# A change to a kernel

A Trainium2 kernel in raw Bass. Each change is traced through the code before it is run; then its result is given, and at the end why.

## The inputs

The reference program's inputs, by name, type and shape:

~~~text
L0_attn_x: float32 [4, 1024, 128]
L0_attn_Wq: float32 [128, 128]
L0_attn_bq: float32 [128]
L0_attn_Wk: float32 [128, 128]
L0_attn_bk: float32 [128]
L0_attn_Wv: float32 [128, 128]
L0_attn_bv: float32 [128]
L0_attn_Wo: float32 [128, 128]
L0_attn_bo: float32 [128]
L0_ffn_centroids: float32 [8, 128]
L0_ffn_ln_g: float32 [8, 128]
L0_ffn_ln_b: float32 [8, 128]
L0_ffn_W1: float32 [8, 128, 512]
L0_ffn_b1: float32 [8, 512]
L0_ffn_W2: float32 [8, 512, 128]
L0_ffn_b2: float32 [8, 128]
L1_attn_Wq: float32 [128, 1024]
L1_attn_Wk: float32 [128, 1024]
L1_attn_Wv: float32 [128, 1024]
L1_attn_Wproj: float32 [1024, 128]
L1_attn_q_rms_w: float32 [64]
L1_attn_k_rms_w: float32 [64]
L1_attn_omega: float32 [16]
L1_attn_u: float32 [16, 64]
L1_ffn_w1_w: float32 [512, 128]
L1_ffn_w1_s: float32 [512]
L1_ffn_w2_w: float32 [512, 128]
L1_ffn_w2_s: float32 [512]
L1_ffn_h1_w: float32 [512, 512]
L1_ffn_h1_s: float32 [512]
L1_ffn_h2_w: float32 [512, 512]
L1_ffn_h2_s: float32 [512]
L1_ffn_w3_w: float32 [128, 512]
L1_ffn_w3_s: float32 [128]
~~~

## The kernel

This version passes the check below. Parts that the changes do not touch are left out, as marked.

~~~python
from contextlib import ExitStack
from itertools import chain
import numpy as np
import concourse.bass as bass
from concourse import mybir
from concourse.alu_op_type import AluOpType as ALU
ACT = mybir.ActivationFunctionType
AX = mybir.AxisListType
F32 = mybir.dt.float32
F32R = mybir.dt.float32r
BF16 = mybir.dt.bfloat16
P = 128
BANK = 512
CHUNK = 512
TILES = CHUNK // P
EPS = 1e-5
POS = 64
MAXROW = 68
MASKED = -1e30
class Lane:
    def __init__(self, nc, engine, name, per):
        self.sem, self.engine, self.per, self.base, self.n = nc.alloc_semaphore(name), engine, per, per, 0
        if per:
            engine.sem_inc(self.sem, per)
    def begin(self, it):
        self.base, self.n = it * self.per + self.per, 0
    def did(self, instruction, k=1):
        instruction.then_inc(self.sem, k)
        self.n += k
        return self.n
    def need(self, engine, number):
        if not (isinstance(self.base, int) and self.base + number == 0):
            engine.wait_ge(self.sem, self.base + number)
def settle(*lanes):
    found, said = [x.n for x in lanes], [x.per for x in lanes]
    assert found == said, (found, said)
def interleave(main, side, n_main, n_side):
    given, left = 0.0, 0
    for n, _ in enumerate(main):
        given += n_side / n_main
        while left < given and next(side, "end") != "end":
            left += 1
        if left < given:
            left = given
    for _ in side:
        pass
def barrier(nc):
    nc.all_engine_barrier()
def sbuf(nc, ctx, name, shape, dt=F32):
    return ctx.enter_context(nc.sbuf_tensor(name, shape, dt))
def attention(nc, ps, const, tag, qh, ql, kh, kl, extra, v_of, y_of, groups, heads, seq):
    NB = 4
    W = seq
    IT = seq // P
    HC = seq // BANK
    two = ql is not None and heads == 2
    wide = P // heads
    R = 4 * heads if heads > 2 else 12
    units = [(c, j) for c in range(HC) for j in range((c + 1) * BANK // P)]
    U = len(units) * heads
    assert U % R == 0 and HC == 2 and groups % NB == 0
    RING = 3
    rows = [(t, j0) for t in range(IT) for j0 in range(0, (t + 1) * P, BANK)]
    CH = len(rows) * heads
    assert CH % RING == 0 and U % RING == 0
    n_load = len(qh) + len(kh) + 1 + len(extra) + (len(ql) + len(kl) if two else 0)
    with ExitStack() as ctx:
        QA = [sbuf(nc, ctx, f"{tag}QA{b}", [P, heads, W], F32R) for b in range(NB)]
        KA = [sbuf(nc, ctx, f"{tag}KA{b}", [P, heads, W], F32R) for b in range(NB)]
        QB = [sbuf(nc, ctx, f"{tag}QB{b}", [P, heads, W], F32R) for b in range(NB)] if two else None
        KB = [sbuf(nc, ctx, f"{tag}KB{b}", [P, heads, W], F32R) for b in range(NB)] if two else None
        V = [sbuf(nc, ctx, f"{tag}V{b}", [P, IT, P]) for b in range(NB)]
# ... lines 73 to 83 left out
        O = ps[:, 6, :]
        D = ps[:, 7, :]
        ld = [nc.alloc_semaphore(f"{tag}_loaded{b}") for b in range(NB)]
        s1_full = nc.alloc_semaphore(f"{tag}_s1_full")
        s1_free = nc.alloc_semaphore(f"{tag}_s1_free")
        mx_done = nc.alloc_semaphore(f"{tag}_mx_done")
        t_full = nc.alloc_semaphore(f"{tag}_t_full")
        neg_full = nc.alloc_semaphore(f"{tag}_neg_full")
        row_full = [nc.alloc_semaphore(f"{tag}_row_full{b}") for b in range(NB)]
        s2_full = nc.alloc_semaphore(f"{tag}_s2_full")
        p_full = nc.alloc_semaphore(f"{tag}_p_full")
        p_free = nc.alloc_semaphore(f"{tag}_p_free")
        d_copied = nc.alloc_semaphore(f"{tag}_d_copied")
        d_turned = nc.alloc_semaphore(f"{tag}_d_turned")
        r_full = nc.alloc_semaphore(f"{tag}_r_full")
        rb_full = nc.alloc_semaphore(f"{tag}_rb_full")
        rb_copied = nc.alloc_semaphore(f"{tag}_rb_copied")
        o_done = nc.alloc_semaphore(f"{tag}_o_done")
        stored = [nc.alloc_semaphore(f"{tag}_stored{c}") for c in range(HC)]
        setup, zeroed = nc.alloc_semaphore(f"{tag}_setup"), nc.alloc_semaphore(f"{tag}_zeroed")
# ... lines 104 to 107 left out
        for c in range(HC):
            nc.vector.sem_inc(stored[c], 16)
        def load(g, b, first=True, second=True):
            parts = []
            if first:
                parts += [(QA, r, s) for r, s in qh] + [(KA, r, s) for r, s in kh]
                if two:
                    parts += [(QB, r, s) for r, s in ql] + [(KB, r, s) for r, s in kl]
            if second:
                parts += [(KA if k else QA, r, s) for k, r, s in extra]
            for buf, (r0, r1), src in parts:
                nc.sync.dma_start(buf[b][r0:r1, :, :].bitcast(F32), src(g)).then_inc(ld[b], 16)
            if first:
                nc.sync.dma_start(V[b][:, :, :], v_of(g)).then_inc(ld[b], 16)
        def loaded(engine, r, b):
            engine.wait_ge(ld[b], (r + 1) * 16 * n_load)
# ... lines 124 to 141 left out
        def turn_maxima(g, b):
            nc.vector.wait_ge(s1_free, (g + 1) * CH + RING)
            upper = mx[:, :, IT // 2:IT]
            nc.vector.tensor_tensor(upper, upper, mx2[:, :, :], ALU.max).then_inc(mx_done, 1)
            nc.tensor.wait_ge(mx_done, g + 1)
            nc.tensor.transpose(S1[0][0:heads * IT, 0:P], mx[:, :, :].rearrange("p h t -> p (h t)"), const["ident"][:, :]).then_inc(t_full, 1)
            nc.vector.wait_ge(t_full, g + 1)
            nc.vector.tensor_scalar(negT[:, b, :], S1[0][0:heads * IT, 0:P], -1.0, None, ALU.mult).then_inc(neg_full, 1)
            nc.sync.wait_ge(neg_full, g + 2)
            nc.sync.dma_start(QA[b][MAXROW:MAXROW + 1, :, :].bitcast(F32), negT[:, b, :].bitcast(F32)).then_inc(row_full[b], 16)
# ... lines 152 to 195 left out
        def copy_den(g, c):
            done = sum(1 for x in units if x[0] <= c) * heads
            nc.scalar.wait_ge(p_free, g * U + done + R)
            if two:
                nc.scalar.activation(den[:, 0:256], D[:, 0:256], ACT.Copy).then_inc(d_copied, 1)
            else:
                nc.scalar.activation(den[:, :], O, ACT.Copy).then_inc(d_copied, 1)
        def turn_den(g, c):
# ... lines 204 to 213 left out
            nc.vector.wait_ge(r_full, (g * HC + c) * 2 + 1)
            nc.vector.tensor_copy(recw[:, :, :], rec[:, :].unsqueeze(2).to_broadcast([P, TILES * heads, wide])).then_inc(r_full, 1)
        def spread(g, c):
            nc.tensor.wait_ge(r_full, (g * HC + c) * 2 + 2)
            for t in range(TILES):
                lhs = recw[:, t * heads:(t + 1) * heads, :].rearrange("p h w -> p (h w)")
                last = nc.tensor.matmul(D[:, t * P:(t + 1) * P], lhs, const["ident"][:, :], start=True, stop=True)
            last.then_inc(rb_full, 1)
            nc.scalar.wait_ge(rb_full, g * HC + c + 1)
            nc.scalar.activation(recb[:, :], D, ACT.Copy).then_inc(rb_copied, 1)
        def normalise(g, c):
            nc.vector.wait_ge(rb_copied, g * HC + c + 1)
            nc.vector.wait_ge(stored[c], (g + 1) * 16)
            nc.vector.tensor_tensor(oT[:, c, :], O, recb[:, :], ALU.mult).then_inc(o_done, 1)
            nc.sync.wait_ge(o_done, g * HC + c + 2)
            nc.sync.dma_start(y_of(g, c), oT[:, c, :]).then_inc(stored[c], 16)
        def step(g, r, b, r2, b2, ahead):
            todo = [(h, t, j0) for h in range(heads) for t, j0 in rows] if ahead else []
            total, given = len(todo), [0]
            weight = [0.0]
            every = len(units) * heads + 10
            def fill(w):
                weight[0] += w
                while todo and given[0] < total * weight[0] / every:
                    maxima(g + 2, r2, b2, *todo.pop(0))
                    given[0] += 1
            def exps(u):
                for h in range(heads):
                    exponentials(g, r, b, u, h)
                    fill(1)
            seam = sum(1 for x in units if x[0] == 0)
            for u in range(len(units)):
                exps(u)
                if u == seam:
                    values(g, b, u - 1)
                    copy_den(g, 0)
                elif u == seam + 1:
                    turn_den(g, 0)
                elif u == seam + 2:
                    spread(g, 0)
                    normalise(g, 0)
                elif u == seam + 3:
                    for x in range(seam, u):
                        values(g, b, x)
                elif u:
                    values(g, b, u - 1)
            fill(1)
            values(g, b, len(units) - 1)
            copy_den(g, 1)
            fill(3)
            turn_den(g, 1)
            fill(3)
            spread(g, 1)
            fill(every)
            normalise(g, 1)
            if ahead:
                turn_maxima(g + 2, b2)
        def load_when_free(g, b):
            nc.sync.wait_ge(p_free, (g - NB + 1) * U + R)
            load(g, b)
# ... lines 274 to 287 left out
        for engine in (nc.sync, nc.tensor):
# ... lines 289 to 311 left out
        barrier(nc)
def layernorm(nc, V, A, x, out, stats, mv, rstd, eps, spare, after):
    V.need(nc.vector, after)
    for t in range(TILES):
        V.did(nc.vector.bn_stats(stats[:, t, :], x[:, t, :]))
    V.need(nc.vector, V.n)
    nc.vector.memset(spare[:, 0:1], 0.0)
    for t in range(TILES):
        V.did(nc.vector.bn_aggr(mv[:, t, :], stats[:, t, :]))
    V.need(nc.scalar, V.n)
    A.did(nc.scalar.activation(rstd[:, :], mv[:, :, 1], ACT.Sqrt, bias=eps[:, 0:1]))
    A.need(nc.vector, A.n)
    V.did(nc.vector.reciprocal(rstd[:, :], rstd[:, :]))
    V.need(nc.vector, V.n)
    for t in range(TILES):
        V.did(nc.vector.tensor_scalar(out[:, t, :], x[:, t, :], mv[:, t, 0:1], rstd[:, t:t + 1],
                                      ALU.subtract, ALU.mult))
    return V.n
def turn(nc, T, A, src, bank, dst, ident):
    for t in range(TILES):
        last = nc.tensor.transpose(bank[:, t * P:(t + 1) * P], src[:, t, :], ident)
    n = T.did(last)
    T.need(nc.scalar, n)
    return A.did(nc.scalar.activation(dst[:, :], bank, ACT.Copy))
def project0(nc, ps, const, ins, scr, tokens, heads):
    scale = float(1.0 / np.sqrt(np.float32(P // heads)))
    PER = {"T": 7, "V": 8, "A": 3}
    with ExitStack() as ctx:
# ... lines 340 to 343 left out
        xT = sbuf(nc, ctx, "p0xT", [P, CHUNK])
# ... lines 345 to 348 left out
        w_in, x_in, out = (nc.alloc_semaphore(f"p0_{s}") for s in ("w_in", "x_in", "out"))
        T, V, A = Lane(nc, nc.tensor, "p0_T", PER["T"]), Lane(nc, nc.vector, "p0_V", PER["V"]), Lane(nc, nc.scalar, "p0_A", PER["A"])
# ... lines 351 to 356 left out
        with nc.Fori(0, tokens // CHUNK) as it:
            for lane in (T, V, A):
                lane.begin(it)
            T.need(nc.sync, 0)
            nc.sync.dma_start(x[:, :, :], ins["x"][bass.ds(it * CHUNK, CHUNK), :].rearrange("(t p) d -> p t d", p=P)).then_inc(x_in, 16)
            nc.tensor.wait_ge(x_in, it * 16 + 16)
            V.need(nc.tensor, 0)
            A.need(nc.tensor, 0)
# ... lines 365 to 368 left out
            v_at = [T.did(nc.tensor.matmul(ps[:, 3 + t, :], xT[:, t * P:(t + 1) * P], wv[:, :], start=True, stop=True))
                    for t in range(TILES)]
            nc.vector.wait_ge(out, it * 16 * 5 + 16 * 5)
            T.need(nc.vector, k_at)
            V.did(nc.vector.tensor_scalar(full[:, 0, :], ps[:, 1, :], bq[:, 0:1], scale, ALU.add, ALU.mult))
# ... lines 374 to 385 left out
            at = bass.ds(it * CHUNK, CHUNK)
            nc.sync.dma_start(scr["v0"][at, :].rearrange("(t p) n -> p t n", p=P), v[:, :, :]).then_inc(out, 16)
            for n, name in enumerate(("q0", "k0")):
                nc.sync.dma_start(scr[name][0, :, at], high[:, n, :].bitcast(F32)).then_inc(out, 16)
                nc.sync.dma_start(scr[name][1, :, at], low[:, n, :].bitcast(F32)).then_inc(out, 16)
        settle(T, V, A)
        nc.sync.wait_ge(out, 16 * 5 * (tokens // CHUNK + 1))
        barrier(nc)
def middle(nc, ps, const, ins, scr, tokens, experts, hidden, heads, dim):
    PER = {"T": 77, "V": 142, "A": 79}
    KC = 4
    FC = hidden // P
    HD = heads * dim
    PAIRS = HD // P
    with ExitStack() as ctx:
# ... lines 401 to 404 left out
        w1 = sbuf(nc, ctx, "mw1", [P, experts, hidden])
        b1 = sbuf(nc, ctx, "mb1", [P, experts, FC])
        w2 = sbuf(nc, ctx, "mw2", [P, experts, FC, P])
# ... lines 408 to 412 left out
        G = sbuf(nc, ctx, "mG", [P, heads])
        om, om1, slopes = (sbuf(nc, ctx, f"m{n}", [P, heads]) for n in ("om", "om1", "slopes"))
        iota = sbuf(nc, ctx, "miota", [P, TILES, experts])
        eps, spare = sbuf(nc, ctx, "meps", [P, 1]), sbuf(nc, ctx, "mspare", [P, 1])
# ... lines 417 to 419 left out
        x1n, xn, accn, acc, x2 = (sbuf(nc, ctx, f"m{n}", [P, TILES, P]) for n in ("x1", "xn", "accn", "acc", "x2"))
        xT, x1T, xnTn, xnT = (sbuf(nc, ctx, f"m{n}", [P, CHUNK]) for n in ("xT", "x1T", "xnTn", "xnT"))
        xe = sbuf(nc, ctx, "mxe", [P, 2, CHUNK])
        stats, mv, rstd = sbuf(nc, ctx, "mst", [P, TILES, 6]), sbuf(nc, ctx, "mmv", [P, TILES, 2]), sbuf(nc, ctx, "mrs", [P, TILES])
# ... lines 424 to 435 left out
        sem = lambda n: nc.alloc_semaphore(f"m_{n}")
        w_in, c_in, j_in = sem("w_in"), sem("c_in"), sem("j_in")
        out_x, out_g, out_v, out_qk = sem("out_x"), sem("out_g"), sem("out_v"), sem("out_qk")
        s0, s1 = sem("setup_v"), sem("setup_a")
# ... lines 440 to 452 left out
        def dve(ins_):
            dv[0] += 1
            ins_.then_inc(s0, 1)
            nc.vector.wait_ge(s0, dv[0])
        def act(ins_):
            ac[0] += 1
            nc.vector.wait_ge(s1, ac[0])
            return ins_
# ... lines 461 to 464 left out
        dve(nc.vector.tensor_reduce(us[:, :], usq[:, :], axis=AX.X, op=ALU.add))
        nc.scalar.wait_ge(s0, dv[0])
        nc.scalar.activation(us[:, :], us[:, :], ACT.Sqrt).then_inc(s1, 1)
        nc.vector.wait_ge(s1, 1)
        dve(nc.vector.tensor_scalar(us[:, :], us[:, :], 1e-6, None, ALU.max))
        dve(nc.vector.reciprocal(us[:, :], us[:, :]))
        dve(nc.vector.scalar_tensor_tensor(usq[:, :], u[:, :], us[:, 0:1], kw[:, :], ALU.mult, ALU.mult))
        nc.sync.wait_ge(s0, dv[0])
        nc.sync.dma_start(scr["ku"], usq[:, :]).then_inc(w_in, 16)
        nc.sync.wait_ge(w_in, n_w + 16)
        nc.sync.dma_start(sq[:, 0:HD], scr["ku"].rearrange("h d -> (h d)").partition_broadcast(P)).then_inc(w_in, 16)
        nc.vector.wait_ge(w_in, n_w + 32)
        dve(nc.vector.tensor_tensor(sq[:, 0:HD], sq[:, 0:HD], wk[:, :], ALU.mult))
        dve(nc.vector.tensor_reduce(G[:, :], sq[:, 0:HD].rearrange("p (h d) -> p h d", d=dim), axis=AX.X, op=ALU.add))
        dve(nc.vector.tensor_scalar(G[:, :], G[:, :], float(1.0 / np.sqrt(dim)), None, ALU.mult))
        dve(nc.vector.scalar_tensor_tensor(om1[:, :], om[:, :], -1.0, om[:, :], ALU.mult, ALU.max))
        nc.scalar.wait_ge(s0, dv[0])
        nc.scalar.activation(om1[:, :], om1[:, :], ACT.Exp, scale=-1.0).then_inc(s1, 1)
        nc.scalar.wait_ge(s1, 2)
        nc.scalar.activation(om1[:, :], om1[:, :], ACT.Ln, bias=1.0).then_inc(s1, 1)
        nc.vector.wait_ge(s1, 3)
        dve(nc.vector.scalar_tensor_tensor(om[:, :], om[:, :], 0.0, om1[:, :], ALU.max, ALU.add))
        dve(nc.vector.tensor_tensor(om[:, :], om[:, :], slopes[:, :], ALU.mult))
        nc.tensor.wait_ge(s0, dv[0])
        nc.scalar.wait_ge(s0, dv[0])
        ident = const["ident"][:, :]
        steps = tokens // CHUNK
# ... lines 492 to 494 left out
        nc.sync.sem_inc(out_qk, 64)
        def tiled(view):
            return view.rearrange("p (t d) -> p t d", d=P)
        def load(c, T, V, A):
            at = bass.ds(c * CHUNK, CHUNK)
            for lane in (T, V, A):
                lane.need(nc.sync, lane.n)
            nc.sync.dma_start(y[:, :, :], scr["y0"][:, at].rearrange("(k p) n -> p k n", p=P)).then_inc(c_in, 16)
            nc.sync.dma_start(x[:, :, :], ins["x"][at, :].rearrange("(t p) d -> p t d", p=P)).then_inc(c_in, 16)
        def before(c, T, V, A):
            V.need(nc.tensor, V.n)
            A.need(nc.tensor, A.n)
            nc.tensor.wait_ge(c_in, c * 32 + 32)
            nc.vector.wait_ge(c_in, c * 32 + 32)
            for t in range(TILES):
                for k in range(KC):
                    last = nc.tensor.matmul(ps[:, 4, t * P:(t + 1) * P], y[:, k, t * P:(t + 1) * P], wo[:, k, :],
                                            start=k == 0, stop=k == KC - 1)
                if t < TILES - 1:
                    yield
            pr = T.did(last)
            T.need(nc.vector, pr)
            V.did(nc.vector.tensor_tensor(r1[:, :, :], tiled(ps[:, 4, :]), x[:, :, :], ALU.add))
            V.need(nc.vector, V.n)
            V.did(nc.vector.tensor_tensor(r1[:, :, :], r1[:, :, :], bo[:, :].unsqueeze(1).to_broadcast([P, TILES, P]), ALU.add))
            n1 = layernorm(nc, V, A, r1, x1n, stats, mv, rstd, eps, spare, V.n)
            yield
            V.need(nc.tensor, n1)
            a = turn(nc, T, A, x1n, ps[:, 5, :], x1T, ident)
            n = layernorm(nc, V, A, x1n, xn, stats, mv, rstd, eps, spare, n1)
            yield
            A.need(nc.tensor, a)
            for t in range(TILES):
                last = nc.tensor.matmul(ps[:, 6, t * experts:(t + 1) * experts], x1T[:, t * P:(t + 1) * P], cent[:, :],
                                        start=True, stop=True)
            lg = T.did(last)
            V.need(nc.tensor, n)
            turn(nc, T, A, xn, ps[:, 7, :], xnTn, ident)
            T.need(nc.vector, lg)
            logits = ps[:, 6, 0:TILES * experts].rearrange("p (t e) -> p t e", e=experts)
            per_tile = [P, TILES, experts]
            V.did(nc.vector.tensor_reduce(top[:, :], logits, axis=AX.X, op=ALU.max))
            V.need(nc.vector, V.n)
            V.did(nc.vector.tensor_tensor(eq[:, :, :], logits, top[:, :].unsqueeze(2).to_broadcast(per_tile), ALU.is_equal))
            V.need(nc.vector, V.n)
            V.did(nc.vector.tensor_tensor(eq[:, :, :], eq[:, :, :], iota[:, :, :], ALU.mult))
            V.need(nc.vector, V.n)
            V.did(nc.vector.tensor_reduce(top[:, :], eq[:, :, :], axis=AX.X, op=ALU.min))
            V.need(nc.vector, V.n)
            o = V.did(nc.vector.tensor_tensor(ohn[:, :, :], iota[:, :, :], top[:, :].unsqueeze(2).to_broadcast(per_tile), ALU.is_equal))
            yield
            V.need(nc.tensor, o)
            for t in range(TILES):
                last = nc.tensor.transpose(ps[0:experts, 4, t * P:(t + 1) * P], ohn[:, t, :], ident)
            T.did(last)
            T.need(nc.scalar, T.n)
            oa = A.did(nc.scalar.activation(ohT[:, :], ps[0:experts, 4, :], ACT.Copy))
            yield
            A.need(nc.tensor, oa)
            for t in range(TILES):
                last = nc.tensor.matmul(ps[:, 5, t * P:(t + 1) * P], ohT[:, t * P:(t + 1) * P], b2[:, :], start=True, stop=True)
            T.did(last)
            T.need(nc.vector, T.n)
            V.did(nc.vector.scalar_tensor_tensor(accn[:, :, :], x1n[:, :, :], 2.0, tiled(ps[:, 5, :]), ALU.mult, ALU.add))
            yield
        def moe(T, V, A):
            xe_at, up_at, h_at, h_read, y_at = {}, {}, {}, {}, {}
            ring, acc_at = [], V.n
            def scaled(e):
                if e >= 2:
                    T.need(nc.vector, up_at[e - 2])
                xe_at[e] = V.did(nc.vector.tensor_scalar(xe[:, e % 2, :], xnT[:, :], gT[:, e:e + 1], bT[:, e:e + 1], ALU.mult, ALU.add))
            V.need(nc.vector, V.n)
            scaled(0)
            for e in range(experts + 1):
# ... lines 570 to 583 left out
                if e:
# ... lines 585 to 599 left out
                    yield
        def handover(T, V, A):
            A.need(nc.vector, A.n)
            T.need(nc.vector, T.n)
            V.need(nc.vector, V.n)
            V.did(nc.vector.tensor_copy(acc[:, :, :], accn[:, :, :]))
            V.did(nc.vector.tensor_copy(oh[:, :, :], ohn[:, :, :]))
            V.did(nc.vector.tensor_copy(xnT[:, :], xnTn[:, :]))
        def ending(c, T, V, A):
            nc.vector.wait_ge(out_x, c * 16 + 16)
            n2 = layernorm(nc, V, A, acc, x2, stats, mv, rstd, eps, spare, V.n)
            V.need(nc.sync, n2)
            nc.sync.dma_start(scr["x2"][bass.ds(c * CHUNK, CHUNK), :].rearrange("(t p) d -> p t d", p=P), x2[:, :, :]).then_inc(out_x, 16)
            V.need(nc.tensor, n2)
            A.need(nc.tensor, A.n)
            a = turn(nc, T, A, x2, ps[:, 2, :], xT, ident)
            A.need(nc.tensor, a)
        def after(c, T, V, A):
            at = bass.ds(c * CHUNK, CHUNK)
            V.need(nc.sync, V.n)
            nc.sync.dma_start(jpos[:, :], ins["jpos"][bass.ds(c, 1), :, :].rearrange("a p t -> (a p) t")).then_inc(j_in, 16)
            V.need(nc.tensor, V.n)
            A.need(nc.tensor, A.n)
# ... lines 623 to 629 left out
            def multiply(k):
# ... lines 631 to 641 left out
                if kind == 2:
                    nc.scalar.wait_ge(out_v, c * 16 * TILES + (t + 1) * 16)
                    vc = A.did(nc.scalar.activation(v[:, :], pair, ACT.Copy))
                    A.need(nc.sync, vc)
                    nc.sync.dma_start(scr["v1"][at, :][t * P:(t + 1) * P, :], v[:, :]).then_inc(out_v, 16)
                    out_at[k] = A, vc
                    return
# ... lines 649 to 719 left out
            nc.vector.wait_ge(j_in, c * 16 + 16)
            V.did(nc.vector.tensor_tensor(gj[:, :, :], g[:, :, :], jpos[:, :].unsqueeze(2).to_broadcast([P, TILES, heads]), ALU.mult))
            V.did(nc.vector.tensor_copy(aug[:, :, 0, :], g[:, :, :]))
            V.need(nc.vector, V.n)
# ... lines 724 to 726 left out
            ag = V.did(nc.vector.tensor_tensor(aug[:, :, 3, :], gj[:, :, :], aug[:, :, 2, :].bitcast(F32), ALU.subtract))
            yield
            V.need(nc.tensor, ag)
            for t in range(TILES):
                last = nc.tensor.transpose(ps[:, 6, t * P:(t + 1) * P],
                                           aug[:, t, :, :].rearrange("p a h -> p (a h)").bitcast(F32), ident)
            tr = T.did(last)
            T.need(nc.scalar, tr)
            nc.scalar.wait_ge(out_g, c * 16 + 16)
            at_ = A.did(nc.scalar.activation(augT[:, :], ps[0:4 * heads, 6, :], ACT.Copy))
            A.need(nc.sync, at_)
            nc.sync.dma_start(scr["g1"][:, at], augT[:, :]).then_inc(out_g, 16)
            yield
        def step(c, T, V, A, last_post, next_pre):
            if next_pre:
                load(c + 1, T, V, A)
            side = chain(*([after(c - 1, T, V, A)] if last_post else []), *([before(c + 1, T, V, A)] if next_pre else []))
            interleave(moe(T, V, A), side, MOE_YIELDS, (AFTER_YIELDS if last_post else 0) + (BEFORE_YIELDS if next_pre else 0))
            ending(c, T, V, A)
            if next_pre:
                handover(T, V, A)
        MOE_YIELDS, AFTER_YIELDS, BEFORE_YIELDS = 8 * experts, 39, 8
        lanes = lambda tag, t, v, a: (Lane(nc, nc.tensor, f"m{tag}_T", t), Lane(nc, nc.vector, f"m{tag}_V", v), Lane(nc, nc.scalar, f"m{tag}_A", a))
        first = lanes("f", 0, 0, 0)
        load(0, *first)
        for _ in before(0, *first):
            pass
        handover(*first)
        step(0, *first, False, True)
        barrier(nc)
        T, V, A = lanes("l", PER["T"], PER["V"], PER["A"])
        with nc.Fori(1, steps - 1) as it:
            for lane in (T, V, A):
                lane.begin(it - 1)
            for e in (nc.sync, nc.tensor, nc.vector, nc.scalar):
                for lane in (T, V, A):
                    if lane.engine is not e:
                        lane.need(e, 0)
            step(it, T, V, A, True, True)
        settle(T, V, A)
        barrier(nc)
        final_lanes = lanes("e", 0, 0, 0)
        step(steps - 1, *final_lanes, True, False)
        for _ in after(steps - 1, *final_lanes):
            pass
        nc.sync.wait_ge(out_x, 16 * (steps + 1))
        nc.sync.wait_ge(out_g, 16 * (steps + 1))
        nc.sync.wait_ge(out_v, 16 * (steps * TILES + 1))
        nc.sync.wait_ge(out_qk, 64 * (steps * TILES + 1))
        barrier(nc)
def final(nc, ps, const, ins, scr, result, tokens, hidden, kc):
    PER = {"T": 15, "V": 33, "A": 15}
    FC = hidden // P
    with ExitStack() as ctx:
        wp = sbuf(nc, ctx, "fwp", [P, kc, P])
        w1, w2 = sbuf(nc, ctx, "fw1", [P, hidden]), sbuf(nc, ctx, "fw2", [P, hidden])
        h1, h2 = sbuf(nc, ctx, "fh1", [P, FC, hidden]), sbuf(nc, ctx, "fh2", [P, FC, hidden])
        w3, s3 = sbuf(nc, ctx, "fw3", [P, FC, P]), sbuf(nc, ctx, "fs3", [P, P])
        sc = sbuf(nc, ctx, "fsc", [P, 4, FC])
        eps, spare = sbuf(nc, ctx, "feps", [P, 1]), sbuf(nc, ctx, "fspare", [P, 1])
        y, x = sbuf(nc, ctx, "fy", [P, kc, CHUNK]), sbuf(nc, ctx, "fx", [P, TILES, P])
        r, x3, res = (sbuf(nc, ctx, f"f{n}", [P, TILES, P]) for n in ("r", "x3", "res"))
        xT = sbuf(nc, ctx, "fxT", [P, CHUNK])
        ha, hb, hc, hd = (sbuf(nc, ctx, f"f{n}", [P, FC, CHUNK]) for n in ("ha", "hb", "hc", "hd"))
        stats, mv, rstd = sbuf(nc, ctx, "fst", [P, TILES, 6]), sbuf(nc, ctx, "fmv", [P, TILES, 2]), sbuf(nc, ctx, "frs", [P, TILES])
        w_in, c_in, out, s0 = (nc.alloc_semaphore(f"f_{n}") for n in ("w_in", "c_in", "out", "s0"))
        weights = [(wp[:, :, :], ins["wproj"]), (w1[:, :], ins["fw1"]), (w2[:, :], ins["fw2"]), (h1[:, :, :], ins["fh1"]),
                   (h2[:, :, :], ins["fh2"]), (w3[:, :, :], ins["fw3"]), (s3[:, :], ins["fs3"].partition_broadcast(P)),
                   (sc[:, :, :], ins["fsc"])]
        for d, s in weights:
            nc.sync.dma_start(d, s).then_inc(w_in, 16)
        nc.vector.memset(eps[:, :], EPS).then_inc(s0, 1)
        nc.scalar.wait_ge(s0, 1)
        for e in (nc.tensor, nc.vector, nc.scalar):
            e.wait_ge(w_in, 16 * len(weights))
        T, V, A = Lane(nc, nc.tensor, "f_T", PER["T"]), Lane(nc, nc.vector, "f_V", PER["V"]), Lane(nc, nc.scalar, "f_A", PER["A"])
        nc.sync.sem_inc(out, 16)
        ident = const["ident"][:, :]
        with nc.Fori(0, tokens // CHUNK) as it:
            for lane in (T, V, A):
                lane.begin(it)
            at = bass.ds(it * CHUNK, CHUNK)
            for e in (nc.sync, nc.tensor, nc.vector, nc.scalar):
                for lane in (T, V, A):
                    if lane.engine is not e:
                        lane.need(e, 0)
            nc.sync.dma_start(y[:, :, :], scr["y1"][:, at].rearrange("(k p) n -> p k n", p=P)).then_inc(c_in, 16)
            nc.sync.dma_start(x[:, :, :], scr["x2"][at, :].rearrange("(t p) d -> p t d", p=P)).then_inc(c_in, 16)
            nc.tensor.wait_ge(c_in, it * 32 + 32)
            nc.vector.wait_ge(c_in, it * 32 + 32)
            for t in range(TILES):
                for k in range(kc):
                    last = nc.tensor.matmul(ps[:, 0, t * P:(t + 1) * P], y[:, k, t * P:(t + 1) * P], wp[:, k, :],
                                            start=k == 0, stop=k == kc - 1)
            T.did(last)
            T.need(nc.vector, T.n)
            V.did(nc.vector.tensor_tensor(r[:, :, :], ps[:, 0, :].rearrange("p (t d) -> p t d", d=P), x[:, :, :], ALU.add))
            n3 = layernorm(nc, V, A, r, x3, stats, mv, rstd, eps, spare, V.n)
            V.need(nc.tensor, n3)
            a = turn(nc, T, A, x3, ps[:, 1, :], xT, ident)
            A.need(nc.tensor, a)
            for f in range(FC):
                nc.tensor.matmul(ps[:, f, :], w1[:, f * P:(f + 1) * P], xT[:, :], start=True, stop=True)
                n = T.did(nc.tensor.matmul(ps[:, 4 + f, :], w2[:, f * P:(f + 1) * P], xT[:, :], start=True, stop=True))
                T.need(nc.scalar, n)
                m = A.did(nc.scalar.activation(ha[:, f, :], ps[:, f, :], ACT.Silu, scale=sc[:, 0, f:f + 1]))
                A.need(nc.vector, m)
                V.did(nc.vector.scalar_tensor_tensor(hb[:, f, :], ps[:, 4 + f, :], sc[:, 1, f:f + 1], ha[:, f, :], ALU.mult, ALU.mult))
            V.need(nc.tensor, V.n)
            for w, src, dst, b0, row in ((h1, hb, hc, 0, 2), (h2, hc, hd, 4, 3)):
                for o in range(FC):
                    for k in range(FC):
                        last = nc.tensor.matmul(ps[:, b0 + o, :], w[:, k, o * P:(o + 1) * P], src[:, k, :], start=k == 0, stop=k == FC - 1)
                    T.did(last)
                    T.need(nc.scalar, T.n)
                    A.did(nc.scalar.activation(dst[:, o, :], ps[:, b0 + o, :], ACT.Gelu, scale=sc[:, row, o:o + 1]))
                A.need(nc.tensor, A.n)
            for t in range(TILES):
                for k in range(FC):
                    last = nc.tensor.matmul(ps[:, 0, t * P:(t + 1) * P], hd[:, k, t * P:(t + 1) * P], w3[:, k, :], start=k == 0, stop=k == FC - 1)
            T.did(last)
            T.need(nc.vector, T.n)
            V.did(nc.vector.tensor_tensor(r[:, :, :], ps[:, 0, :].rearrange("p (t d) -> p t d", d=P),
                                          s3[:, :].unsqueeze(1).to_broadcast([P, TILES, P]), ALU.mult))
            V.need(nc.vector, V.n)
            V.did(nc.vector.tensor_tensor(r[:, :, :], r[:, :, :], x3[:, :, :], ALU.add))
            nc.vector.wait_ge(out, it * 16 + 16)
            n4 = layernorm(nc, V, A, r, res, stats, mv, rstd, eps, spare, V.n)
            V.need(nc.sync, n4)
            nc.sync.dma_start(result[at, :].rearrange("(t p) d -> p t d", p=P), res[:, :, :]).then_inc(out, 16)
        settle(T, V, A)
        nc.sync.wait_ge(out, 16 * (tokens // CHUNK + 1))
def build(nc, ins, result, B, S, upto=5):
    tokens = B * S
    H0, H1, DIM1 = 16, 16, 64
    D0 = P // H0
    ps = nc.alloc_psum_tensor("ps", [P, 8, BANK], F32)
    def scratch(name, shape):
        return nc.dram_tensor(name, shape, F32, kind="Internal").ap()
    scr = {"q0": scratch("s_q0", [2, P, tokens]), "k0": scratch("s_k0", [2, P, tokens]), "v0": scratch("s_v0", [tokens, 512]),
           "y0": scratch("s_y0", [512, tokens]), "x2": scratch("s_x2", [tokens, P]), "ku": scratch("s_ku", [H1, DIM1]),
           "q1": scratch("s_q1", [2, H1 * DIM1, tokens]), "k1": scratch("s_k1", [2, H1 * DIM1, tokens]),
           "v1": scratch("s_v1", [tokens, H1 * DIM1]), "g1": scratch("s_g1", [4 * H1, tokens]),
           "y1": scratch("s_y1", [H1 * DIM1, tokens]), "zero": scratch("s_zero", [4 * S])}
    with ExitStack() as ctx:
        const = {n: sbuf(nc, ctx, f"c_{n}", s, d) for n, s, d in (
            ("ident", [P, P], F32), ("identb", [P, P], BF16), ("mask_ij", [P, P], BF16), ("mask_ji", [P, P], BF16),
            ("ones", [P, 32], F32), ("pick0", [P, 4], F32), ("pick1", [P, 4], F32))}
        c_in, c_set = nc.alloc_semaphore("c_in"), nc.alloc_semaphore("c_set")
        with ExitStack() as tmp:
            mask, zero = sbuf(nc, tmp, "c_mask", [P, 2, P]), sbuf(nc, tmp, "c_zero", [1, 4 * S])
            for d, s in ((const["ident"][:, :], ins["ident"]), (mask[:, :, :], ins["mask"]), (const["pick0"][:, :], ins["pick0"]),
                         (const["pick1"][:, :], ins["pick1"])):
                nc.sync.dma_start(d, s).then_inc(c_in, 16)
            nc.vector.wait_ge(c_in, 64)
            nc.vector.tensor_copy(const["identb"][:, :], const["ident"][:, :]).then_inc(c_set, 1)
            nc.vector.tensor_copy(const["mask_ij"][:, :], mask[:, 0, :]).then_inc(c_set, 1)
            nc.vector.tensor_copy(const["mask_ji"][:, :], mask[:, 1, :]).then_inc(c_set, 1)
            nc.vector.memset(const["ones"][:, :], 1.0).then_inc(c_set, 1)
            nc.vector.memset(zero[:, :], 0.0).then_inc(c_set, 1)
            nc.sync.wait_ge(c_set, 5)
            nc.sync.dma_start(scr["zero"].rearrange("(a n) -> a n", a=1), zero[:, :]).then_inc(c_in, 16)
            nc.sync.wait_ge(c_in, 80)
            barrier(nc)
        if upto >= 1:
            project0(nc, ps, const, ins, scr, tokens, H0)
        const["zeros"] = scr["zero"].rearrange("(h n) -> h n", n=S)[0:2, :]
        def batch(g, per):
            return g // per, g % per
        def head_rows(src, part, per, heads, dim):
            def of(g):
                b, m = batch(g, per)
                return src[part, bass.ds(m * (heads * dim), heads * dim), bass.ds(b * S, S)].rearrange("(h d) i -> d h i", d=dim)
            return of
        def values_of(src, per):
            def of(g):
                b, m = batch(g, per)
                return src[bass.ds(b * S, S), bass.ds(m * P, P)].rearrange("(t p) n -> p t n", p=P)
            return of
        def out_of(dst, per):
            def of(g, c):
                b, m = batch(g, per)
                return dst[bass.ds(m * P, P), bass.ds(b * S + c * BANK, BANK)]
            return of
        def zeros_for(heads):
            return lambda g: scr["zero"].rearrange("(a h n) -> a h n", a=1, n=S)[:, 0:heads, :]
        if upto >= 2:
            with ExitStack() as pos:
                p_in = nc.alloc_semaphore("a0_p_in")
# ... lines 916 to 930 left out
        if upto >= 4:
            with ExitStack() as pos:
                p_in = nc.alloc_semaphore("a1_p_in")
# ... lines 934 to 942 left out
                def slopes_of(g):
                    b, m = batch(g, per)
                    return scr["g1"].rearrange("(a h) n -> a h n", a=4)[:, bass.ds(m * 2, 2), bass.ds(b * S, S)]
# ... lines 946 to 951 left out
def layout(a):
    f = np.float32
    x = a["L0_attn_x"]
    B, S, _ = x.shape
    E, _, F = a["L0_ffn_W1"].shape
    C = np.ascontiguousarray
# ... lines 958 to 999 left out
    o["jpos"] = C(np.tile(pos, B).reshape(B * S // CHUNK, TILES, P).transpose(0, 2, 1))
    o["slopes"] = np.array([2.0 ** (-(n + 1) / 2) for n in range(16)], f)
    o["iota"] = np.tile(np.arange(E, dtype=f) - E, (TILES, 1))
# ... lines 1003 to 1008 left out
def kernel(**inputs):
    import concourse.bacc as bacc
    from concourse.bass_utils import run_bass_kernel_spmd
    arrays, B, S = layout({k: np.asarray(v) for k, v in inputs.items()})
    nc = bacc.Bacc("TRN2", target_bir_lowering=False, num_devices=1)
    given, ins = {}, {}
    for name, a in arrays.items():
        given[f"in_{name}"] = np.ascontiguousarray(a)
        ins[name] = nc.dram_tensor(f"in_{name}", a.shape, mybir.dt.from_np(a.dtype), kind="ExternalInput").ap()
    result = nc.dram_tensor("out_0", (B * S, P), F32, kind="ExternalOutput").ap()
# ... lines 1019 to 1022 left out
~~~

## The check

Each version is built for the chip and then run in the instruction-level simulator with its race detector on. The run must end, and the outputs must be finite and agree with the reference within bounds. A version can fail by a data race, a semaphore race, a deadlock, NaN or inf, wrong values, a read of memory that it has not written, or a refusal by the build. The simulator fills memory that was never written with NaN and refuses most reads of bytes that still belong to an earlier tile. The race detector takes semaphore waits and drains, with what follows from them, as order. Queue order serves between TensorE's matmuls and transposes, except in the row-tile case below; on another engine it does not order a compute instruction's write after an earlier compute instruction's read, whatever the distance. It also counts as data races, when nothing orders them, two engines on one PSUM bank and 32-partition quadrant, reads included; two matmuls from different row tiles of one tiling mode into one bank and quadrant; and two Pool instructions in which different Q7 cores both read or both write the same 16 partitions, the cores being counted from each operand's start partition. A wait on an engine's compute instruction covers its earlier compute instructions. Most reads of SBUF or PSUM bytes last written under another tensor's name are refused, padding included.

## Change 1, to the kernel above

~~~diff
--- before.py
+++ after.py
@@ -775,7 +775,7 @@
         nc.sync.wait_ge(out_qk, 64 * (steps * TILES + 1))
         barrier(nc)
 def final(nc, ps, const, ins, scr, result, tokens, hidden, kc):
-    PER = {"T": 15, "V": 33, "A": 15}
+    PER = {"T": 19, "V": 36, "A": 15}
     FC = hidden // P
     with ExitStack() as ctx:
         wp = sbuf(nc, ctx, "fwp", [P, kc, P])
@@ -785,8 +785,8 @@
         sc = sbuf(nc, ctx, "fsc", [P, 4, FC])
         eps, spare = sbuf(nc, ctx, "feps", [P, 1]), sbuf(nc, ctx, "fspare", [P, 1])
         y, x = sbuf(nc, ctx, "fy", [P, kc, CHUNK]), sbuf(nc, ctx, "fx", [P, TILES, P])
-        r, x3, res = (sbuf(nc, ctx, f"f{n}", [P, TILES, P]) for n in ("r", "x3", "res"))
-        xT = sbuf(nc, ctx, "fxT", [P, CHUNK])
+        r, x3n, x3, x3l, res = (sbuf(nc, ctx, f"f{n}", [P, TILES, P]) for n in ("r", "x3n", "x3", "x3l", "res"))
+        xT, xTn = sbuf(nc, ctx, "fxT", [P, CHUNK]), sbuf(nc, ctx, "fxTn", [P, CHUNK])
         ha, hb, hc, hd = (sbuf(nc, ctx, f"f{n}", [P, FC, CHUNK]) for n in ("ha", "hb", "hc", "hd"))
         stats, mv, rstd = sbuf(nc, ctx, "fst", [P, TILES, 6]), sbuf(nc, ctx, "fmv", [P, TILES, 2]), sbuf(nc, ctx, "frs", [P, TILES])
         w_in, c_in, out, s0 = (nc.alloc_semaphore(f"f_{n}") for n in ("w_in", "c_in", "out", "s0"))
@@ -799,63 +799,134 @@
         nc.scalar.wait_ge(s0, 1)
         for e in (nc.tensor, nc.vector, nc.scalar):
             e.wait_ge(w_in, 16 * len(weights))
-        T, V, A = Lane(nc, nc.tensor, "f_T", PER["T"]), Lane(nc, nc.vector, "f_V", PER["V"]), Lane(nc, nc.scalar, "f_A", PER["A"])
         nc.sync.sem_inc(out, 16)
         ident = const["ident"][:, :]
-        with nc.Fori(0, tokens // CHUNK) as it:
+        steps = tokens // CHUNK
+        def tiled(view):
+            return view.rearrange("p (t d) -> p t d", d=P)
+        def load(c, T, V, A):
+            at = bass.ds(c * CHUNK, CHUNK)
             for lane in (T, V, A):
-                lane.begin(it)
-            at = bass.ds(it * CHUNK, CHUNK)
+                lane.need(nc.sync, lane.n)
+            nc.sync.dma_start(y[:, :, :], scr["y1"][:, at].rearrange("(k p) n -> p k n", p=P)).then_inc(c_in, 16)
+            nc.sync.dma_start(x[:, :, :], scr["x2"][at, :].rearrange("(t p) d -> p t d", p=P)).then_inc(c_in, 16)
+        def before(c, T, V, A):
+            V.need(nc.tensor, V.n)
+            A.need(nc.tensor, A.n)
+            nc.tensor.wait_ge(c_in, c * 32 + 32)
+            nc.vector.wait_ge(c_in, c * 32 + 32)
+            for t in range(TILES):
+                for k in range(kc):
+                    last = nc.tensor.matmul(ps[:, 6, t * P:(t + 1) * P], y[:, k, t * P:(t + 1) * P], wp[:, k, :],
+                                            start=k == 0, stop=k == kc - 1)
+                if t < TILES - 1:
+                    yield
+            pr = T.did(last)
+            T.need(nc.vector, pr)
+            V.did(nc.vector.tensor_tensor(r[:, :, :], tiled(ps[:, 6, :]), x[:, :, :], ALU.add))
+            n3 = layernorm(nc, V, A, r, x3n, stats, mv, rstd, eps, spare, V.n)
+            yield
+            yield
+            V.need(nc.tensor, n3)
+            turn(nc, T, A, x3n, ps[:, 7, :], xTn, ident)
+            yield
+        def network(T, V, A):
+            ring = []
+            def bank():
+                if len(ring) >= 4:
+                    lane, n = ring[-4]
+                    lane.need(nc.tensor, n)
+                return ps[:, len(ring) % 4, :]
+            V.need(nc.tensor, V.n)
+            A.need(nc.tensor, A.n)
+            for f in range(FC):
+                b = bank()
+                n = T.did(nc.tensor.matmul(b, w1[:, f * P:(f + 1) * P], xT[:, :], start=True, stop=True))
+                T.need(nc.scalar, n)
+                m = A.did(nc.scalar.activation(ha[:, f, :], b, ACT.Silu, scale=sc[:, 0, f:f + 1]))
+                ring.append((A, m))
+                yield
+                b = bank()
+                n = T.did(nc.tensor.matmul(b, w2[:, f * P:(f + 1) * P], xT[:, :], start=True, stop=True))
+                T.need(nc.vector, n)
+                A.need(nc.vector, m)
+                ring.append((V, V.did(nc.vector.scalar_tensor_tensor(hb[:, f, :], b, sc[:, 1, f:f + 1], ha[:, f, :], ALU.mult, ALU.mult))))
+                yield
+            for w, src, dst, row in ((h1, hb, hc, 2), (h2, hc, hd, 3)):
+                made = ring[-1]
+                for o in range(FC):
+                    b = bank()
+                    for k in range(FC):
+                        if o == 0:
+                            lane, n = ring[2 * k + 1] if row == 2 else ring[2 * FC + k]
+                            lane.need(nc.tensor, n)
+                        last = nc.tensor.matmul(b, w[:, k, o * P:(o + 1) * P], src[:, k, :], start=k == 0, stop=k == FC - 1)
+                        if k % 2 and k < FC - 1:
+                            yield
+                    n = T.did(last)
+                    T.need(nc.scalar, n)
+                    ring.append((A, A.did(nc.scalar.activation(dst[:, o, :], b, ACT.Gelu, scale=sc[:, row, o:o + 1]))))
+                    yield
+        def handover(T, V, A):
+            for lane in (A, T, V):
+                lane.need(nc.vector, lane.n)
+            V.did(nc.vector.tensor_copy(x3l[:, :, :], x3[:, :, :]))
+            V.need(nc.vector, V.n)
+            V.did(nc.vector.tensor_copy(x3[:, :, :], x3n[:, :, :]))
+            V.did(nc.vector.tensor_copy(xT[:, :], xTn[:, :]))
+        def after(c, T, V, A):
+            V.need(nc.tensor, V.n)
+            A.need(nc.tensor, A.n)
+            for t in range(TILES):
+                for k in range(FC):
+                    last = nc.tensor.matmul(ps[:, 5, t * P:(t + 1) * P], hd[:, k, t * P:(t + 1) * P], w3[:, k, :], start=k == 0, stop=k == FC - 1)
+                if t % 2 and t < TILES - 1:
+                    yield
+            pr = T.did(last)
+            yield
+            T.need(nc.vector, pr)
+            V.need(nc.vector, V.n)
+            V.did(nc.vector.tensor_tensor(r[:, :, :], tiled(ps[:, 5, :]), s3[:, :].unsqueeze(1).to_broadcast([P, TILES, P]), ALU.mult))
+            V.need(nc.vector, V.n)
+            V.did(nc.vector.tensor_tensor(r[:, :, :], r[:, :, :], x3l[:, :, :], ALU.add))
+            nc.vector.wait_ge(out, c * 16 + 16)
+            n4 = layernorm(nc, V, A, r, res, stats, mv, rstd, eps, spare, V.n)
+            V.need(nc.sync, n4)
+            nc.sync.dma_start(result[bass.ds(c * CHUNK, CHUNK), :].rearrange("(t p) d -> p t d", p=P), res[:, :, :]).then_inc(out, 16)
+            yield
+        def step(c, T, V, A, last_post, next_pre):
+            if next_pre:
+                load(c + 1, T, V, A)
+            side = chain(*([after(c - 1, T, V, A)] if last_post else []), *([before(c + 1, T, V, A)] if next_pre else []))
+            interleave(network(T, V, A), side, NETWORK_YIELDS, (AFTER_YIELDS if last_post else 0) + (BEFORE_YIELDS if next_pre else 0) + 1)
+            handover(T, V, A)
+        NETWORK_YIELDS, AFTER_YIELDS, BEFORE_YIELDS = 2 * FC + 4 * FC, 3, 6
+        lanes = lambda tag, t, v, a: (Lane(nc, nc.tensor, f"f{tag}_T", t), Lane(nc, nc.vector, f"f{tag}_V", v), Lane(nc, nc.scalar, f"f{tag}_A", a))
+        nc.vector.memset(x3[:, :, :], 0.0).then_inc(s0, 1)
+        nc.vector.wait_ge(s0, 2)
+        first = lanes("f", 0, 0, 0)
+        load(0, *first)
+        for _ in before(0, *first):
+            pass
+        handover(*first)
+        step(0, *first, False, True)
+        barrier(nc)
+        T, V, A = lanes("l", PER["T"], PER["V"], PER["A"])
+        with nc.Fori(1, steps - 1) as it:
+            for lane in (T, V, A):
+                lane.begin(it - 1)
             for e in (nc.sync, nc.tensor, nc.vector, nc.scalar):
                 for lane in (T, V, A):
                     if lane.engine is not e:
                         lane.need(e, 0)
-            nc.sync.dma_start(y[:, :, :], scr["y1"][:, at].rearrange("(k p) n -> p k n", p=P)).then_inc(c_in, 16)
-            nc.sync.dma_start(x[:, :, :], scr["x2"][at, :].rearrange("(t p) d -> p t d", p=P)).then_inc(c_in, 16)
-            nc.tensor.wait_ge(c_in, it * 32 + 32)
-            nc.vector.wait_ge(c_in, it * 32 + 32)
-            for t in range(TILES):
-                for k in range(kc):
-                    last = nc.tensor.matmul(ps[:, 0, t * P:(t + 1) * P], y[:, k, t * P:(t + 1) * P], wp[:, k, :],
-                                            start=k == 0, stop=k == kc - 1)
-            T.did(last)
-            T.need(nc.vector, T.n)
-            V.did(nc.vector.tensor_tensor(r[:, :, :], ps[:, 0, :].rearrange("p (t d) -> p t d", d=P), x[:, :, :], ALU.add))
-            n3 = layernorm(nc, V, A, r, x3, stats, mv, rstd, eps, spare, V.n)
-            V.need(nc.tensor, n3)
-            a = turn(nc, T, A, x3, ps[:, 1, :], xT, ident)
-            A.need(nc.tensor, a)
-            for f in range(FC):
-                nc.tensor.matmul(ps[:, f, :], w1[:, f * P:(f + 1) * P], xT[:, :], start=True, stop=True)
-                n = T.did(nc.tensor.matmul(ps[:, 4 + f, :], w2[:, f * P:(f + 1) * P], xT[:, :], start=True, stop=True))
-                T.need(nc.scalar, n)
-                m = A.did(nc.scalar.activation(ha[:, f, :], ps[:, f, :], ACT.Silu, scale=sc[:, 0, f:f + 1]))
-                A.need(nc.vector, m)
-                V.did(nc.vector.scalar_tensor_tensor(hb[:, f, :], ps[:, 4 + f, :], sc[:, 1, f:f + 1], ha[:, f, :], ALU.mult, ALU.mult))
-            V.need(nc.tensor, V.n)
-            for w, src, dst, b0, row in ((h1, hb, hc, 0, 2), (h2, hc, hd, 4, 3)):
-                for o in range(FC):
-                    for k in range(FC):
-                        last = nc.tensor.matmul(ps[:, b0 + o, :], w[:, k, o * P:(o + 1) * P], src[:, k, :], start=k == 0, stop=k == FC - 1)
-                    T.did(last)
-                    T.need(nc.scalar, T.n)
-                    A.did(nc.scalar.activation(dst[:, o, :], ps[:, b0 + o, :], ACT.Gelu, scale=sc[:, row, o:o + 1]))
-                A.need(nc.tensor, A.n)
-            for t in range(TILES):
-                for k in range(FC):
-                    last = nc.tensor.matmul(ps[:, 0, t * P:(t + 1) * P], hd[:, k, t * P:(t + 1) * P], w3[:, k, :], start=k == 0, stop=k == FC - 1)
-            T.did(last)
-            T.need(nc.vector, T.n)
-            V.did(nc.vector.tensor_tensor(r[:, :, :], ps[:, 0, :].rearrange("p (t d) -> p t d", d=P),
-                                          s3[:, :].unsqueeze(1).to_broadcast([P, TILES, P]), ALU.mult))
-            V.need(nc.vector, V.n)
-            V.did(nc.vector.tensor_tensor(r[:, :, :], r[:, :, :], x3[:, :, :], ALU.add))
-            nc.vector.wait_ge(out, it * 16 + 16)
-            n4 = layernorm(nc, V, A, r, res, stats, mv, rstd, eps, spare, V.n)
-            V.need(nc.sync, n4)
-            nc.sync.dma_start(result[at, :].rearrange("(t p) d -> p t d", p=P), res[:, :, :]).then_inc(out, 16)
+            step(it, T, V, A, True, True)
         settle(T, V, A)
-        nc.sync.wait_ge(out, 16 * (tokens // CHUNK + 1))
+        barrier(nc)
+        final_lanes = lanes("e", 0, 0, 0)
+        step(steps - 1, *final_lanes, True, False)
+        for _ in after(steps - 1, *final_lanes):
+            pass
+        nc.sync.wait_ge(out, 16 * (steps + 1))
 def build(nc, ins, result, B, S, upto=5):
     tokens = B * S
     H0, H1, DIM1 = 16, 16, 64
~~~

### Trace

1. The diff by hunk.
 - `PER` in `final` becomes T 19, V 36, A 15.
 - New SBUF tensors `x3n`, `x3l`, `xTn`.
 - The single loop is replaced by `load` (`y`, `x`, `c_in`), `before` (bank 6 matmul, `r`, `x3n`, bank 7, `xTn`), `network` (banks 0 to 3 as a ring; `ha`, `hb`, `hc`, `hd`), `handover` (`x3l`, `x3`, `xT`), `after` (bank 5, `r`, `res`, `out`) and `step`.
 - A memset of `x3` counts on `s0`.
 - Three lane sets replace one: `first`, the loop's, and `final_lanes`. The loop is now `nc.Fori(1, steps - 1)`.

2. Lane counts. The old T total of 15 is 1 + 1 + FC + 2·FC + 1, so FC is 4.
 - T: `before` 2 (`pr` and the `turn`), `network` 8 + 8, `after` 1, giving 19.
 - V: `layernorm` does 4 + 4 + 1 + 4 = 13. `before` is 14, `network` 4, `after` 2 + 13 = 15, `handover` 3, giving 36.
 - A: `before` 2, `network` 4 + 8, `after` 1, giving 15.
 
 `settle` agrees with all three. In trip it = 1, `begin(0)` sets the base to `per`, matching the initial `sem_inc`. In trip 2 the base is 2·per.

3. Space. With kc = 8, `y` is 16 KiB, `ha` to `hd` 32, `h1` and `h2` 16, and the rest about 27 KiB per partition. That is about 91 KiB, far below the 208 KiB usable.

4. Which token block does each buffer hold? `before(0)` makes `x3n` = X0. The first `handover` puts the memset zeros in `x3l`, X0 in `x3`, and its transpose in `xT`. `step(0)` runs `network` on block 0 and `before(1)`; its handover gives `x3l` = X0, `x3` = X1. Trip it = 1 runs `after(0)` with `x3l` = X0, `network` on block 1 and `before(2)`. A middle trip c pairs `after(c-1)` with X(c-1). The last `step` runs `after(steps-2)` and then `handover` unconditionally, so `x3l` = X(steps-1), which the trailing `after(steps-1)` needs. The stale `x3n` and `xTn` copied there were written earlier and are never used again. Block pairing is consistent.

5. First reads under new names. `x3` is read first by `tensor_copy(x3l, x3)`. The memset writes it, and `nc.vector.wait_ge(s0, 2)` precedes the read. `x3n` comes from `layernorm`, `xTn` from `turn`; `handover` waits for A, T and V before reading them. Scalar's `wait_ge(s0, 1)` is for `eps`; both increments come from Vector in order.

6. Can `network` of block c overwrite `hd` before `after(c-1)` has read it? The side rate is 10/24 per main yield. The f loop has 8 yields and the `h1` layer 4·2 = 8, so the first `hd` activation is issued after main yield 17. By yield 3 `given` is 1.25, so two `next` calls on the side have issued all four token tiles of `after`. The Gelu waits `T.need(nc.scalar, n)` with a later n on the same lane. Tensor matmuls complete in program order, as the Trainium skill's TensorE page states, so n covers the `after` reads. That overwrite is ordered.

7. Bank ring. `bank()` with len(ring) = m uses bank m % 4 and waits on `ring[-4]`, entry m − 4, the previous reader of that bank.
 - m = 4 (f = 2) waits for entry 0, the Silu on bank 0.
 - m = 8 waits for entry 4; m = 15 waits for entry 11.
 - m = 0 to 3 rely on `V.need(nc.tensor, V.n)` and `A.need(nc.tensor, A.n)` at the top, which cover the last trip's readers.
 
 Each append follows its use, so the index is right at the second `bank()` of an f trip too. Banks 5, 6 and 7 belong to the side alone, so no reader meets a foreign write.

8. Inputs of the hidden layers. For `h1`, `ring[2 * k + 1]` is the V entry of `hb[:, k]`. For `h2`, `ring[2 * FC + k]` is entry 8 + k, the A entry of `hc[:, k]`. Only o = 0 waits, but later o are behind it on the Tensor queue. The yield at k = 1 leaves a bank's accumulation group open while side matmuls run. The Trainium skill's PSUM page says `first_mm` clears bits only over its own bank; the side uses banks 5 to 7, so the open sum survives.

9. Overwrites of activations across trips. `ha` (Scalar) was read by Vector last trip: the loop top makes Scalar wait on V at 0, the whole previous trip. `hb` (Vector) and `hc` (Scalar) were read by Tensor: the `T.need` just before each write covers them. `step(0)` and the last step are separated by barriers.

10. `r`, `stats`, `mv`, `rstd` shared by `after` and `before`. `chain` runs them one after the other. Does Vector's write of `r` in `before` follow its own earlier reads in `after`, given that its queue does not order that? `before` opens with `V.need(nc.tensor, V.n)`, its matmuls follow, and Vector waits `pr`; that chain covers the reads. In `after`, `V.need(nc.vector, V.n)` stands directly before the `r` write. `layernorm` starts with `V.need(nc.vector, after)`, where after is V.n, protecting `stats`, `mv` and `x3n`; `pr` also covers the old transposes of `x3n`. Scalar waits V.n before `rstd`.

11. `handover` hazards. The old `x3l` readers are covered by the V wait in the loop over lanes. `x3` is overwritten only after `V.need(nc.vector, V.n)` for the `x3l` copy. `xT` follows the T wait. In the next trip, `V.need(nc.tensor, V.n)` orders Tensor's `xT` read after the copy. The Scalar write of `xTn` follows transposes that waited on `n3`, a later Vector count than the preceding copy; the loop top also waits.

12. DMA semaphores. `load(c+1)` waits all three lanes on sync, after both Tensor and Vector passed `c_in` at c·32 + 32, so block c + 1 cannot satisfy block c's wait; `y` and `x` are free. `out`: `after(c)` waits c·16 + 16. At c = 0 that is the initial 16, at c = 1 it is 32 after result 0, and at the end sync waits 16·(steps + 1), with `steps` stores done. `res` is not rewritten while a store reads it.

13. Hang check. Each wait names a count whose instruction was issued earlier in the program. `interleave` pulls the side without blocking and drains it at the end; the yield totals 24, 3 and 6 affect the pacing, not whether the side is drained. New operands keep legal forms: each Vector instruction has at most one PSUM input, and Tensor output goes to one bank.

14. Weighing. No fault was found among orders, counts, block pairing or first writes. The riskiest new access is the `hd` write beside `after`'s matmuls of the prior block; `T.need(nc.scalar, n)`, with the side's early placement, closes it. Next is `r` shared by both side parts, closed by `T.need(nc.vector, pr)` and `V.need`. The omitted parts of `build` and `kernel` are not changed. The forecast is a pass.

Verdict before the run: it passes the check (chance of passing: 93 in 100).

### Result

The version passed the check.

## Why change 1 passed

A near version failed with a data race:

~~~text
PsumBankConflict: PSUM bank conflict (core 0): DVE READ(ps) and the earlier PE WRITE(ps) both use PSUM bank 3, partitions 0-31, and nothing orders them: the earlier instruction is PE instruction #12100 and engine DVE is only synchronized with PE instructions through #12099.
Prior Instruction I-28875 :  PE Matmult out=[dt.float32@ps_set+1536:[[4096, 128], [1, 512]]] in=[dt.float32@fxT_set:[[512, 128], [1, 512]], dt.float32@fw2_set+128:[[512, 128], [1, 128]]] start_tensor_calc=True stop_tensor_calc=True tile_size=(128, 128) tile_position=(0, 0)  update:S[fl_T]++1
[cut]
~~~

From that version to this one:

~~~diff
--- before.py
+++ after.py
@@ -881,7 +881,8 @@
                 for k in range(FC):
                     last = nc.tensor.matmul(ps[:, 5, t * P:(t + 1) * P], hd[:, k, t * P:(t + 1) * P], w3[:, k, :], start=k == 0, stop=k == FC - 1)
-                if t % 2:
+                if t % 2 and t < TILES - 1:
                     yield
             pr = T.did(last)
+            yield
             T.need(nc.vector, pr)
             V.need(nc.vector, V.n)
~~~

The easiest place to break was where `after` hands control back. `Lane.did` numbers an instruction when Python calls it, but the semaphore counts in Tensor queue order. So no other counted Tensor instruction may be issued between a matmul and its `T.did`. In `after`, `if t % 2 and t < TILES - 1:` yields only at t = 1, and the new `yield` follows `pr = T.did(last)`.

The near version's `if t % 2:` also yielded at t = 3, before that `T.did(last)`. At 10/24 per main yield, the second side call comes after main yield 3, and `network` then issues the f = 1 `w2` matmul. It took number n, the f = 2 `w1` matmul took n + 1 before main yield 5, and the earlier-queued `last` received n + 2 at the third side call. On the queue `last` raised the count to n first, so `T.need(nc.vector, n)` passed one instruction early.

The message fits: `fw2_set+128` is f = 1, `ps_set+1536` is bank 3, and Vector is synchronized only through #12099, while the matmul is #12100. The DVE read is likely `scalar_tensor_tensor`, and #12099 likely `last`. The numbering rule comes from the code, the bank rule from the message and the Trainium skill's PSUM page.

On a chip. No chip run of this version is shown, and a pass in the simulator leaves that open.

The trace in hindsight. The forecast was right. Step 6 placed the side's second call at main yield 3, exactly where the near version broke, and step 7 checked the bank ring. Neither these nor step 13, which says each wait names "a count whose instruction was issued earlier in the program", compared the order of `did` calls with the Tensor queue order. That equality, kept by the place of the `yield`, is what the waits on T for `n` and `pr` in the trace rely on, so the main risk was assumed rather than closed. The counts 19, 36, 15, the 24, 3 and 6 yields and the ring indices recount correctly. The run settles these orders for the simulator only.

To carry over. When a change interleaves generators that share a numbered semaphore lane, check at each `yield` that no issued instruction still awaits its `did`, so that numbers follow the queue order.
